# A change to a kernel

A Trainium2 kernel in Tile. Each change is traced through the code before it is run; then its result is given, and at the end why.

## The kernel

This version passes the check below. Parts that the changes do not touch are left out, as marked.

~~~python
from contextlib import ExitStack, nullcontext
import concourse.bass as bass
import concourse.tile as tile
from concourse import mybir
from concourse.masks import make_identity
from concourse._compat import with_exitstack
F32 = mybir.dt.float32
BF16 = mybir.dt.bfloat16
F32R = mybir.dt.float32r
AF = mybir.ActivationFunctionType
ALU = mybir.AluOpType
AX = mybir.AxisListType
P = 128
N_HEADS = 32
GROUP = 64
LN_EPS = 1e-5
RMS_EPS = 2.0**-23
MASKED = -3.0e38
@with_exitstack
def macaron_block(
    ctx: ExitStack,
    tc: tile.TileContext,
    x: bass.AP,
    wq_t: bass.AP,
    wk_t: bass.AP,
    wv_t: bass.AP,
    wo_t: bass.AP,
    w_gate_up: bass.AP,
    w_proj: bass.AP,
    out: bass.AP,
):
    nc = tc.nc
    B, T, D = x.shape
    FF = w_proj.shape[1]
    TB, DC, FC = T // P, D // P, FF // P
    DK = D // N_HEADS
    NG = P // 32
    const = ctx.enter_context(tc.tile_pool(name="const", bufs=1))
    small = ctx.enter_context(tc.tile_pool(name="small", bufs=4))
    dram = ctx.enter_context(tc.tile_pool(name="dram", bufs=1, space=bass.MemoryType.DRAM))
    ident = const.tile([P, P], F32, name="ident")
    make_identity(nc, ident)
    ident16 = const.tile([P, P], BF16, name="ident16")
    nc.vector.tensor_copy(ident16, ident)
    ones = const.tile([P, 1], F32, name="ones")
    nc.vector.memset(ones, 1.0)
    mhalf = const.tile([P, TB], F32, name="mhalf")
    nc.vector.memset(mhalf, -0.5)
    scale = 1.0 / float(DK) ** 0.5
    by_group = ident.rearrange("p (g r) -> p g r", r=32)
    half0 = const.tile([P, 1], F32, name="half0")
    half1 = const.tile([P, 1], F32, name="half1")
    at16 = const.tile([P, 1], F32, name="at16")
    at0 = const.tile([P, 1], F32, name="at0")
    nc.vector.tensor_reduce(half0, by_group[:, :, :DK], AX.XY, ALU.add)
    nc.vector.tensor_reduce(half1, by_group[:, :, DK:], AX.XY, ALU.add)
    nc.vector.tensor_reduce(at16, by_group[:, :, DK : DK + 1], AX.XY, ALU.add)
    nc.vector.tensor_reduce(at0, by_group[:, :, 0:1], AX.XY, ALU.add)
    scale0 = const.tile([P, 1], F32, name="scale0")
    scale1 = const.tile([P, 1], F32, name="scale1")
    nc.vector.tensor_scalar(scale0, half0, scale, None, ALU.mult)
    nc.vector.tensor_scalar(scale1, half1, scale, None, ALU.mult)
    window = const.tile([P, 2 * P], F32, name="window")
    nc.gpsimd.memset(window, 0.0)
    nc.gpsimd.affine_select(
        out=window, in_=window, compare_op=ALU.is_ge, fill=MASKED,
        base=P, pattern=[[-1, 2 * P]], channel_multiplier=1,
    )
    nc.gpsimd.affine_select(
        out=window, in_=window, compare_op=ALU.is_ge, fill=MASKED,
        base=0, pattern=[[1, 2 * P]], channel_multiplier=-1,
    )
# ... lines 73 to 78 stand in the diff
        return stack.enter_context(
            tc.tile_pool(name=name, bufs=bufs, space=space, reuse_waits="tile")
# ... lines 81 to 130 stand in the diff
        if split:
            xs = xspool.tile([P, 2, DC, T], F32R, tag="xs", name=f"xs_{name}")
        else:
            xs = xspool.tile([P, DC, T], F32, tag="xs", name=f"xs_{name}")
        mv = small.tile([P, TB, 2], F32, tag="mv", name=f"mv_{name}")
        rstd = small.tile([P, TB], F32, tag="nrstd", name=f"rstd_{name}")
        def statistics(t):
            st = small.tile([P, 6], F32, tag="st", name=f"st_{name}_{t}")
            nc.vector.bn_stats(st, xt[:, t, :])
            nc.vector.bn_aggr(mv[:, t, :], st)
            if t == TB - 1:
                var = small.tile([P, TB], F32, tag="nvar", name=f"var_{name}")
                nc.vector.tensor_scalar(var, mv[:, :, 1], LN_EPS, None, ALU.add)
                inv_sqrt(rstd, var)
        xns = {}
        def scaled(t):
            xns[t] = xnpool.tile([P, D], F32, tag="xn", name=f"xn_{name}_{t}")
            nc.vector.tensor_scalar(
                xns[t], xt[:, t, :], mv[:, t, 0:1], rstd[:, t : t + 1], ALU.subtract, ALU.mult
            )
        def transposed(t):
            xn = xns.pop(t)
            pt = psum.tile([P, DC, P], F32, tag=tag, name=f"ptn_{name}_{t}")
            for c in range(DC):
                nc.tensor.transpose(pt[:, c, :], xn[:, c * P : (c + 1) * P], ident)
            cols = slice(t * P, (t + 1) * P)
            if split:
                nc.scalar.copy(xs[:, 0, :, cols], pt)
                nc.vector.tensor_tensor(
                    xs[:, 1, :, cols], pt, xs[:, 0, :, cols].bitcast(F32), ALU.subtract
                )
            else:
# ... lines 163 to 306 stand in the diff
        xspool = pool(s, "xs_b", 2)
        xnpool = pool(s, "xn_b", 2)
        fixed = {
            name: pool(s, f"{name}_b", 1)
            for name in ("wv", "wq", "wk", "vones0", "negs", "wo", "vones1")
        }
        ring = pool(s, "ring_b", 4)
        probs = pool(s, "probs_b", 3)
        opool = pool(s, "o_b", 8)
        work = pool(s, "work_b", 3)
        ps_s = pool(s, "ps_s", 6, PSUM)
        ps_av = pool(s, "ps_av", 1, PSUM)
        ps_mm = pool(s, "ps_mm_b", 1, PSUM)
        xss, norms = {}, {}
        def row_loaded(b):
            xt = xpool.tile([P, TB, D], F32, tag="x", name=f"x_b{b}")
            nc.sync.dma_start(xt, rows_a[b])
            xss[b], *norms[b] = norm(xnpool, xspool, ps_s, "s", xt, False, f"b{b}")
        row_loaded(0)
        attn_w = {}
        for name, src in (("wv", wv_t), ("wq", wq_t), ("wk", wk_t), ("wo", wo_t)):
            attn_w[name] = fixed[name].tile([P, DC, D], F32, name=f"{name}_sb")
            nc.sync.dma_start(attn_w[name], src.rearrange("(c p) e -> p c e", p=P))
        vones = [
            fixed[f"vones{i}"].tile([P, TB, N_HEADS, 2 * DK], F32, name=f"vones{i}_sb")
            for i in range(2)
        ]
        negs = [fixed["negs"].tile([P, TB, P], F32, name=f"negs{i}") for i in range(2)]
        for tile_ in vones:
            nc.gpsimd.memset(tile_[:, :, :, DK:], 1.0)
        for tile_ in negs:
            nc.gpsimd.memset(tile_, 0.0)
        later, xrs = [], {}
        abTs, qs, ks, kz, pTs, avs, abs_, os_, oTs = {}, {}, {}, {}, {}, {}, {}, {}, {}
        NJ = DC
        units = B * NJ * TB
        def of(u):
            return u // TB // NJ, u // TB % NJ, u % TB
        def sum_of_products(name, pairs, done):
            space, tag = (ps_mm, "mm") if 0 <= u < units else (ps_s, "s")
            ps = space.tile([P, T], F32, tag=tag, name=name)
            for n, (lhs, rhs) in enumerate(pairs):
                nc.tensor.matmul(ps, lhs, rhs, start=(n == 0), stop=(n == len(pairs) - 1))
            done(ps)
        def project(w, b, j, done):
            cols = slice(j * P, (j + 1) * P)
            pairs = [(attn_w[w][:, k, cols], xss[b][:, k, :]) for k in range(DC)]
            sum_of_products(f"{w}_{b}_{j}", pairs, done)
        def queries(i):
            project("wq", i // NJ, i % NJ, lambda ps: queries_kept(i, ps))
        def queries_kept(i, ps):
            qs[i] = [ring.tile([P, T], F32, tag=f"q{h}", name=f"q{h}_{i}") for h in range(2)]
            nc.scalar.activation(qs[i][0], ps, AF.Copy, scale=scale0)
            nc.scalar.activation(qs[i][1], ps, AF.Copy, scale=scale1)
        def keys(i):
            project("wk", i // NJ, i % NJ, lambda ps: keys_kept(i, ps))
        def keys_kept(i, ps):
            ks[i] = ring.tile([P, T], F32, tag="k", name=f"k_{i}", bufs=3)
            nc.scalar.copy(ks[i], ps)
            kz[i] = {}
            later.extend([(i, 0, half0, at16), (i, 1, half1, at0)])
        def keys_of_head(i, h, kept, at):
            kz[i][h] = ring.tile([P, T], F32, tag=f"kz{h}", name=f"kz{h}_{i}")
            nc.gpsimd.tensor_scalar(kz[i][h], ks[i], kept, at, ALU.mult, ALU.add)
        def values(b, t):
            rows = slice(t * P, (t + 1) * P)
            pairs = [(xss[b][:, k, rows], attn_w["wv"][:, k, :]) for k in range(DC)]
            sum_of_products(
                f"wv_{b}_{t}", pairs,
                lambda ps: nc.vector.tensor_copy(
                    vones[b % 2][:, t, :, :DK], ps.rearrange("p (h d) -> p h d", d=DK)
                ),
            )
        def scores_tile(name):
            return [
                ps_s.tile([P, 2, 2 * P], F32, tag="s", name=f"{name}_{g}") for g in range(NG)
            ]
        def maxima(u):
            i, t = u // TB, u % TB
            n = 2 if t else 1
            at = slice((t + 1 - n) * P, (t + 1) * P)
            tiles = scores_tile(f"sm_{u}")
            for h in range(2):
                for g in range(NG):
                    r = slice(32 * g, 32 * g + 32)
                    nc.tensor.matmul(
                        tiles[g][:, h, : n * P], qs[i][h][r, t * P : (t + 1) * P], ks[i][r, at],
# ... lines 394 to 396 left out
            for g in range(NG):
                for h in range(2):
                    col = 32 * g + (DK if h == 0 else 0)
                    seen = work.tile([P, 2 * P], F32, tag="seen", name=f"seen_{u}_{g}_{h}", bufs=2)
                    nc.vector.tensor_tensor_reduce(
                        out=seen[:, : n * P], in0=tiles[g][:, h, : n * P],
                        in1=window[:, (2 - n) * P :], scale=-1.0, scalar=3.4e38,
                        op0=ALU.add, op1=ALU.min, accum_out=neg[:, t, col : col + 1],
                    )
        def subtract(i):
            pt = ps_s.tile([P, TB, P], F32, tag="s", name=f"neg_{i}")
            for t in range(TB):
                nc.tensor.transpose(pt[:, t, :], negs[i % 2][:, t, :], ident)
            flat = pt.rearrange("p t q -> p (t q)")
            for h, at in enumerate((at16, at0)):
                nc.vector.scalar_tensor_tensor(qs[i][h], flat, at, qs[i][h], ALU.mult, ALU.add)
        def probabilities(u):
            i, t = u // TB, u % TB
            n = min(2, TB - t)
            at = slice(t * P, (t + n) * P)
            tiles = scores_tile(f"sp_{u}")
            for h in range(2):
                for g in range(NG):
                    r = slice(32 * g, 32 * g + 32)
                    nc.tensor.matmul(
                        tiles[g][:, h, : n * P], kz[i][h][r, t * P : (t + 1) * P], qs[i][h][r, at],
# ... lines 423 to 425 left out
            for g in range(NG):
                under = pT[:, 2 * g : 2 * g + 2, : n * P]
                if g == 1:
                    nc.vector.tensor_scalar(
                        under, tiles[g][:, :, : n * P], -1.0, 0.0, ALU.mult, ALU.max
                    )
                else:
                    nc.scalar.activation(under, tiles[g][:, :, : n * P], AF.Relu, scale=-1.0)
            seen = pT[:, :, : n * P]
            nc.scalar.activation(seen, seen, AF.Exp, scale=-1.0)
            for m in range(n):
                half = pT[:, :, m * P : (m + 1) * P]
                sign = 1 if m == 0 else -1
                nc.gpsimd.affine_select(
                    out=half, in_=half, compare_op=ALU.is_ge, fill=0.0, base=0,
# ... lines 441 to 443 left out
        def weighted(u):
# ... lines 445 to 448 left out
            for h in range(2):
                blocks = [(t - 1, 1), (t, 0)] if t else [(t, 0)]
                for n, (block, m) in enumerate(blocks):
                    for g in range(NG):
                        nc.tensor.matmul(
# ... lines 454 to 456 left out
                            start=(n == 0), stop=(n == len(blocks) - 1),
                        )
            if t % 2 == 1:
                abs_[i] = work.tile([P, 2, 2, P], F32, tag="ab", name=f"ab_{u}", bufs=2)
                nc.scalar.copy(abs_[i], avs.pop(i))
        def turned(u):
            i, t = u // TB, u % TB
            pt = abTs[i] = ps_s.tile([P, 2, 2, P], F32, tag="s", name=f"abT_{u}")
            ab = abs_.pop(i)
            for m in range(2):
                for h in range(2):
                    nc.tensor.transpose(pt[:, m, h, :], ab[:, h, m, :], ident)
        def divided(u):
            i, t = u // TB, u % TB
            rows = abTs.pop(i).rearrange("p m h (g r) -> p (m h) g r", r=32)
            rden = small.tile([P, 4, NG, 1], F32, tag="rden", name=f"rden_{u}")
            nc.vector.reciprocal(rden, rows[:, :, :, DK : DK + 1])
            os_[i] = work.tile([P, 2, NG, 2, DK], F32, tag="o", name=f"o_{u}", bufs=2)
            for m in range(2):
                for h in range(2):
                    nc.vector.tensor_tensor(
                        os_[i][:, m, :, h, :], rows[:, 2 * m + h, :, :DK],
                        rden[:, 2 * m + h].to_broadcast([P, NG, DK]), ALU.mult,
                    )
        def turned_back(u):
            i, t = u // TB, u % TB
            if t == 1:
                oTs[i] = opool.tile([P, T], F32, tag="oT", name=f"oT_{i}")
            o = os_.pop(i)
            back = ps_s.tile([P, 2, P], F32, tag="s", name=f"oTp_{u}")
            for m in range(2):
                nc.tensor.transpose(
                    back[:, m, :], o[:, m].rearrange("p g h d -> p (g h d)"), ident
                )
            nc.scalar.copy(
                oTs[i][:, (t - 1) * P : (t + 1) * P], back.rearrange("p m q -> p (m q)")
            )
        def residual_loaded(b, t):
            xrs[b, t] = work.tile([P, D], F32, tag="xr", name=f"xr_{b}_{t}")
            nc.scalar.dma_start(xrs[b, t], rows_a[b][:, t, :])
        def output(b, t):
            xr = xrs.pop((b, t))
            rows = slice(t * P, (t + 1) * P)
            pairs = [(oTs[NJ * b + j][:, rows], attn_w["wo"][:, j, :]) for j in range(NJ)]
            def done(ps):
                nc.vector.tensor_tensor(xr, ps, xr, ALU.add)
                nc.sync.dma_start(rows_b[b][:, t, :], xr)
            sum_of_products(f"wo_{b}_{t}", pairs, done)
        AHEAD = 6
        row = NJ * TB
        engines = {
            mybir.EngineType.PE, mybir.EngineType.DVE, mybir.EngineType.Activation,
            mybir.EngineType.Pool,
        }
        s.enter_context(tc.manual_schedule(engines=engines))
        for u in range(-row - row // 2 - 2, units + row):
            i, t = u // TB, u % TB
            b, j = i // NJ, i % NJ
            if b == -2 and j == 2:
                with tc.high_priority():
                    if t == 0:
                        for block in range(TB):
                            norms[0][0](block)
                    for part in norms[0][1:]:
                        part(t)
            if 0 <= u < units:
                probabilities(u)
            if later:
                keys_of_head(*later.pop(0))
            if 0 <= u - 1 < units:
                weighted(u - 1)
            if t == 0 and 0 <= b - 1 < B:
# ... lines 529 to 531 left out
            if j in (1, 2) and 0 < b + 2 < B:
                norms[b + 2][j - 1](t)
            if 0 <= u - 1 + AHEAD < units and (u - 1 + AHEAD) % TB == TB - 1:
                subtract((u - 1 + AHEAD) // TB)
            if b == -1 and j >= 2 and t < 2:
                values(0, 2 * (j - 2) + t)
            if t == 0 and 0 < b + 1 < B:
                values(b + 1, j)
            if t == 1 and 0 <= b - 1 < B:
                output(b - 1, j)
            if t == 2 and 0 <= i + 3 < B * NJ:
                queries(i + 3)
            if t == 3 and 0 <= i + 3 < B * NJ:
                keys(i + 3)
            if j == 2 and 0 < b + 2 < B:
                norms[b + 2][2](t)
            if 0 <= u - 1 < units and (u - 1) % 2 == 1:
                turned(u - 1)
# ... lines 550 to 552 left out
            if j == 0 and t == 3 and 0 < b + 2 < B:
                row_loaded(b + 2)
        s.close()
    ffn_stage("a", lambda b: tokens(x, b), lambda b: rows_a[b], True)
    attention_stage()
    ffn_stage("c", lambda b: rows_b[b], lambda b: tokens(out, b), False)
def kernel(L0_attn_x, L0_attn_Wq, L0_attn_Wk, L0_attn_Wv, L0_attn_Wo, L0_ffn_w_gate_up, L0_ffn_w_proj):
# ... lines 560 to 563 left out
    arrays = {
        "x_dram": L0_attn_x,
        "wq_t_dram": np.asarray(L0_attn_Wq).T,
        "wk_t_dram": np.asarray(L0_attn_Wk).T,
        "wv_t_dram": np.asarray(L0_attn_Wv).T,
        "wo_t_dram": np.asarray(L0_attn_Wo).T,
# ... lines 570 to 573 left out
    args = [
        nc.dram_tensor(name, a.shape, mybir.dt.from_np(a.dtype), kind="ExternalInput").ap()
        for name, a in arrays.items()
    ]
    args.append(nc.dram_tensor("out_dram", arrays["x_dram"].shape, F32, kind="ExternalOutput").ap())
# ... lines 579 to 582 left out
~~~

## The check

Each version is built for the chip and then run in the instruction-level simulator with its race detector on. The run must end, and the outputs must be finite and agree with the reference within bounds. A version can fail by a data race, a semaphore race, a deadlock, NaN or inf, wrong values, a read of memory that it has not written, or a refusal by the build. The simulator fills memory that was never written with NaN and refuses most reads of bytes that still belong to an earlier tile. Tile gives a tile its slot at its first write; tiles of one tag take their slots in the order in which the code first writes them, while other ready work may be reordered; a deadlock over slots is found when the kernel is built.

## Change 1, to the kernel above

~~~diff
--- before.py
+++ after.py
@@ -73,6 +73,7 @@
     rows_a = [dram.tile([P, TB, D], F32, name=f"rows_a{b}") for b in range(B)]
     rows_b = [dram.tile([P, TB, D], F32, name=f"rows_b{b}") for b in range(B)]
     wgu_kept = [dram.tile([P, 2 * DC, P], F32, name=f"wgu_kept{c}") for c in range(FC)]
+    h_kept = [dram.tile([P, T], F32, name=f"h_kept{c}") for c in range(FC)]
     wp_kept = [dram.tile([P, 2, D], F32, name=f"wp_kept{u}") for u in range(FC // 2)]
     PSUM = bass.MemoryType.PSUM
     def pool(stack, name, bufs, space=bass.MemoryType.SB):
@@ -81,50 +82,65 @@
         )
     def tokens(hbm, b):
         return hbm[b].rearrange("(t p) d -> p t d", p=P)
-    def quantise(stage, ps_tr, src, dst, kept, blocks, name):
-        n0, n1 = src.shape[1], src.shape[2]
-        ng = n0 * n1 // GROUP
-        tiles = {}
-        def bf16(tag):
-            tiles[tag] = stage.tile([P, n0, n1], BF16, tag=f"q_{tag}", name=f"q_{tag}_{name}")
-            return tiles[tag]
+    class Quantised:
+        def __init__(self, stage, ps_tr, src, dst, kept, blocks, kind, name):
+            self.stage, self.ps_tr, self.src, self.dst, self.kept = stage, ps_tr, src, dst, kept
+            self.blocks, self.kind, self.name = blocks, kind, name
+            self.shape = [P, src.shape[1], src.shape[2]]
+            self.ahead = 2 if kind == "g" else 1
+            self.ng = src.shape[1] * src.shape[2] // GROUP
+        def bf16(self, tag, bufs=1):
+            return self.stage.tile(
+                self.shape, BF16, tag=f"q_{tag}", name=f"q_{tag}_{self.name}", bufs=bufs
+            )
+        @staticmethod
         def grouped(t):
             return t.rearrange("p a b -> p (a b)").rearrange("p (g e) -> p g e", e=GROUP)
-        def scales():
-            wf = stage.tile([P, n0, n1], F32, tag="wf", name=f"wf_{name}")
-            nc.sync.dma_start(wf, src)
-            mag = bf16("mag")
-            nc.scalar.activation(mag, wf, AF.Abs)
-            ssum = small.tile([P, ng], F32, tag="q_sum", name=f"qsum_{name}")
-            nc.vector.tensor_reduce(ssum, grouped(mag), AX.X, ALU.add)
-            sc = small.tile([P, ng], BF16, tag="q_sc", name=f"qsc_{name}")
-            nc.vector.tensor_scalar(sc, ssum, 1.0 / GROUP, 1e-8, ALU.mult, ALU.max)
-            nc.scalar.copy(grouped(bf16("step")), sc.unsqueeze(2).to_broadcast([P, ng, GROUP]))
-            nc.scalar.activation(bf16("sgn"), wf, AF.Sign)
-        def rest():
-            step, mag, sgn = (tiles[tag] for tag in ("step", "mag", "sgn"))
-            diff, keep = bf16("diff"), bf16("keep")
-            nc.vector.tensor_tensor(diff, step, mag, ALU.subtract)
-            nc.vector.tensor_tensor(keep, diff, mag, ALU.is_lt)
-            nc.vector.tensor_tensor(diff, mag, diff, ALU.add)
-            nc.vector.tensor_tensor(keep, keep, sgn, ALU.mult)
-            wt = mag
-            nc.vector.tensor_tensor(wt, diff, keep, ALU.mult)
-            pt = ps_tr.tile([P, len(blocks), P], BF16, tag="tr", name=f"ptq_{name}")
-            for n, (i, k) in enumerate(blocks):
-                nc.tensor.transpose(pt[:, n, :], wt[:, i, k * P : (k + 1) * P], ident16)
-            nc.scalar.copy(dst, pt)
-            nc.sync.dma_start(kept, dst.bitcast(F32))
-        return scales, rest
+        def load(self):
+            self.wf = self.stage.tile(self.shape, F32, tag="wf", name=f"wf_{self.name}", bufs=2)
+            nc.sync.dma_start(self.wf, self.src)
+        def magnitude_and_sign(self):
+            self.mag = self.bf16(f"mag_{self.kind}", self.ahead)
+            nc.scalar.activation(self.mag, self.wf, AF.Abs)
+            self.sgn = self.bf16(f"sgn_{self.kind}", self.ahead)
+            nc.scalar.activation(self.sgn, self.wf, AF.Sign)
+        def scales(self):
+            ssum = small.tile([P, self.ng], F32, tag="q_sum", name=f"qsum_{self.name}")
+            nc.vector.tensor_reduce(ssum, self.grouped(self.mag), AX.X, ALU.add)
+            self.sc = small.tile([P, self.ng], BF16, tag="q_sc", name=f"qsc_{self.name}")
+            nc.vector.tensor_scalar(self.sc, ssum, 1.0 / GROUP, 1e-8, ALU.mult, ALU.max)
+        def spread(self):
+            self.step = self.bf16(f"step_{self.kind}")
+            nc.scalar.copy(
+                self.grouped(self.step),
+                self.sc.unsqueeze(2).to_broadcast([P, self.ng, GROUP]),
+            )
+        def first_half(self):
+            self.diff, self.keep = self.bf16("diff"), self.bf16("keep")
+            nc.vector.tensor_tensor(self.diff, self.step, self.mag, ALU.subtract)
+            nc.vector.tensor_tensor(self.keep, self.diff, self.mag, ALU.is_lt)
+        def second_half(self):
+            nc.vector.tensor_tensor(self.diff, self.mag, self.diff, ALU.add)
+            nc.vector.tensor_tensor(self.keep, self.keep, self.sgn, ALU.mult)
+            self.wt = self.bf16("wt", 2)
+            nc.vector.tensor_tensor(self.wt, self.diff, self.keep, ALU.mult)
+        def turned(self):
+            pt = self.ps_tr.tile(
+                [P, len(self.blocks), P], BF16, tag="tr", name=f"ptq_{self.name}"
+            )
+            for n, (i, k) in enumerate(self.blocks):
+                nc.tensor.transpose(pt[:, n, :], self.wt[:, i, k * P : (k + 1) * P], ident16)
+            nc.scalar.copy(self.dst, pt)
+            nc.sync.dma_start(self.kept, self.dst.bitcast(F32))
     def quantise_gate_up(stage, ps_tr, wgu, c):
         src = w_gate_up.rearrange("(i c p) d -> c p i d", i=2, p=P)[c]
         blocks = [(i, k) for i in range(2) for k in range(DC)]
-        return quantise(stage, ps_tr, src, wgu[c], wgu_kept[c], blocks, f"gu{c}")
+        return Quantised(stage, ps_tr, src, wgu[c], wgu_kept[c], blocks, "g", f"gu{c}")
     def quantise_proj(stage, ps_tr, wp, u):
         src = w_proj.rearrange("(i p) h -> p i h", p=P)[:, :, 2 * P * u : 2 * P * (u + 1)]
         blocks = [(i, k) for k in range(2) for i in range(DC)]
         dst, kept = (t.rearrange("p k (i d) -> p (k i) d", d=P) for t in (wp[u], wp_kept[u]))
-        return quantise(stage, ps_tr, src, dst, kept, blocks, f"p{u}")
+        return Quantised(stage, ps_tr, src, dst, kept, blocks, "p", f"p{u}")
     def inv_sqrt(dst, src):
         nc.gpsimd.tensor_tensor(dst, src, mhalf, ALU.pow)
     def norm(xnpool, xspool, psum, tag, xt, split, name):
@@ -163,144 +179,272 @@
                 nc.scalar.copy(xs[:, :, cols], pt)
         return xs, statistics, scaled, transposed
     LAG = 2
-    def ffn(work, hpool, ps_acc, ps_mm, wgu, wp, xt, xs, name, chunk, ms=None):
-        ops = [ps_acc.tile([P, D], F32, tag="acc", name=f"o_{name}_{t}") for t in range(TB)]
-        sumsq = None if ms else work.tile([P, T], F32, tag="ss", name=f"ss_{name}", bufs=2)
-        hs = {}
-        for c in range(FC + LAG):
-            chunk(c)
-            if c < FC:
-                gu = []
-                for i in range(2):
-                    ps = ps_mm.tile([P, T], F32, tag="mm", name=f"gu_{name}_{c}_{i}")
-                    for k in range(DC):
-                        for s in range(2):
-                            nc.tensor.matmul(
-                                ps, wgu[c][:, i * DC + k, :], xs[:, s, k, :],
-                                start=(k == 0 and s == 0), stop=(k == DC - 1 and s == 1),
-                            )
-                    gu.append(ps)
-                sg = work.tile([P, T], F32, tag="w", name=f"sg_{name}_{c}")
-                nc.scalar.activation(sg, gu[0], AF.Silu)
-                h = work.tile([P, T], F32, tag="w", name=f"h_{name}_{c}")
-                nc.vector.tensor_tensor(h, gu[1], sg, ALU.mult)
-                hs[c] = hpool.tile([P, 2, T], F32R, tag="hs", name=f"hs_{name}_{c}")
-                nc.scalar.copy(hs[c][:, 0, :], h)
-                nc.vector.tensor_tensor(
-                    hs[c][:, 1, :], h, hs[c][:, 0, :].bitcast(F32), ALU.subtract
-                )
-                if ms:
-                    sq = work.tile([P, T], F32, tag="w", name=f"sq_{name}_{c}")
-                    nc.scalar.activation(sq, h, AF.Square)
-                    for t in range(TB):
-                        nc.tensor.matmul(
-                            ms[:, t : t + 1], sq[:, t * P : (t + 1) * P], ones,
-                            start=(c == 0 and t == 0), stop=(c == FC - 1 and t == TB - 1),
-                        )
-                elif c == 0:
-                    nc.gpsimd.tensor_tensor(sumsq, h, h, ALU.mult)
-                else:
-                    sq = work.tile([P, T], F32, tag="w", name=f"sq_{name}_{c}")
-                    nc.gpsimd.tensor_tensor(sq, h, h, ALU.mult)
-                    nc.gpsimd.tensor_tensor(sumsq, sumsq, sq, ALU.add)
-            if c >= LAG:
-                e = c - LAG
-                ht = hs.pop(e)
-                for t in range(TB):
-                    for s in range(2):
-                        nc.tensor.matmul(
-                            ops[t], ht[:, s, t * P : (t + 1) * P], wp[e // 2][:, e % 2, :],
-                            start=(e == 0 and s == 0), stop=(e == FC - 1 and s == 1),
-                        )
-        if not ms:
-            ms = ps_mm.tile([P, TB], F32, tag="mm", name=f"ms_{name}")
+    def ffn_stage(kind, source, target, first):
+        s = ExitStack()
+        EARLY = 11
+        wpools = [pool(s, f"weights0_{kind}", 1)]
+        xspools = [pool(s, f"xs0_{kind}", 1)]
+        xpool = pool(s, f"x_{kind}", 2)
+        xnpool = pool(s, f"xn_{kind}", 2)
+        wpools.append(pool(s, f"weights1_{kind}", 1))
+        xspools.append(pool(s, f"xs1_{kind}", 1))
+        wpool = pool(s, f"weights2_{kind}", 1)
+        hpool = pool(s, f"h_{kind}", 3)
+        work = pool(s, f"work_{kind}", 5)
+        if not first:
+            ps_tr = pool(s, f"ps_tr_{kind}", 2, PSUM)
+        ps_acc = pool(s, f"ps_acc_{kind}", 4, PSUM)
+        ps_mm = pool(s, f"ps_mm_{kind}", 2, PSUM)
+        if first:
+            ps_tr = pool(s, f"ps_tr_{kind}", 2, PSUM)
+        wgu = [
+            wpools[c >= EARLY].tile([P, 2 * DC, P], F32R, name=f"wgu_{kind}{c}")
+            for c in range(FC)
+        ]
+        wp = [wpool.tile([P, 2, D], F32R, name=f"wp_{kind}{u}") for u in range(FC // 2)]
+        xts, xss, norms = {}, {}, {}
+        def row_loaded(b):
+            xts[b] = xpool.tile([P, TB, D], F32, tag="x", name=f"x_{kind}{b}")
+            nc.sync.dma_start(xts[b], source(b))
+            xss[b], *norms[b] = norm(
+                xnpool, xspools[b % 2], ps_tr, "tr", xts[b], True, f"{kind}{b}"
+            )
+        def gate_or_up(b, c, i):
+            ps = ps_mm.tile([P, T], F32, tag="mm", name=f"gu_{kind}{b}_{c}_{i}")
+            for k in range(DC):
+                for part in range(2):
+                    nc.tensor.matmul(
+                        ps, wgu[c][:, i * DC + k, :], xss[b][:, part, k, :],
+                        start=(k == 0 and part == 0), stop=(k == DC - 1 and part == 1),
+                    )
+            return ps
+        def work_tile(what, b, c):
+            return work.tile([P, T], F32, tag="w", name=f"{what}_{kind}{b}_{c}")
+        def silu(b, c, gate):
+            sg = work_tile("sg", b, c)
+            nc.scalar.activation(sg, gate, AF.Silu)
+            return sg
+        def product(b, c, up, sg):
+            h = work_tile("h", b, c)
+            nc.vector.tensor_tensor(h, up, sg, ALU.mult)
+            return h
+        def high_term(b, c, h):
+            hs = hpool.tile([P, 2, T], F32R, tag="hs", name=f"hs_{kind}{b}_{c}")
+            nc.scalar.copy(hs[:, 0, :], h)
+            return hs
+        def low_term(h, hs):
+            nc.vector.tensor_tensor(hs[:, 1, :], h, hs[:, 0, :].bitcast(F32), ALU.subtract)
+        def outputs(b):
+            return [
+                ps_acc.tile([P, D], F32, tag="acc", name=f"o_{kind}{b}_{t}") for t in range(TB)
+            ]
+        def project(ops, e, hs):
+            for t in range(TB):
+                for part in range(2):
+                    nc.tensor.matmul(
+                        ops[t], hs[:, part, t * P : (t + 1) * P], wp[e // 2][:, e % 2, :],
+                        start=(e == 0 and part == 0), stop=(e == FC - 1 and part == 1),
+                    )
+        def sums_of(b, sumsq):
+            ms = ps_mm.tile([P, TB], F32, tag="mm", name=f"ms_{kind}{b}")
             for t in range(TB):
                 nc.tensor.matmul(
                     ms[:, t : t + 1], sumsq[:, t * P : (t + 1) * P], ones, start=True, stop=True
                 )
-        var = small.tile([P, TB], F32, tag="var", name=f"var_{name}")
-        nc.vector.tensor_scalar(var, ms, 1.0 / FF, RMS_EPS, ALU.mult, ALU.add)
-        rms = small.tile([P, TB], F32, tag="rstd", name=f"rms_{name}")
-        inv_sqrt(rms, var)
-        half = small.tile([P, TB], F32, tag="half", name=f"half_{name}")
-        nc.vector.tensor_scalar(half, rms, 0.5, None, ALU.mult)
-        for t in range(TB):
-            nc.vector.scalar_tensor_tensor(
-                xt[:, t, :], ops[t], half[:, t : t + 1], xt[:, t, :], ALU.mult, ALU.add
-            )
-    def ffn_stage(kind, source, target, first):
-        with ExitStack() as s:
-            EARLY = 11
-            wpools = [pool(s, f"weights0_{kind}", 1)]
-            xspools = [pool(s, f"xs0_{kind}", 1)]
-            xpool = pool(s, f"x_{kind}", 2)
-            xnpool = pool(s, f"xn_{kind}", 2)
-            wpools.append(pool(s, f"weights1_{kind}", 1))
-            xspools.append(pool(s, f"xs1_{kind}", 1))
-            wpool = pool(s, f"weights2_{kind}", 1)
-            hpool = pool(s, f"h_{kind}", 3)
-            work = pool(s, f"work_{kind}", 6)
-            if not first:
-                ps_tr = pool(s, f"ps_tr_{kind}", 2, PSUM)
-            ps_acc = pool(s, f"ps_acc_{kind}", 4, PSUM)
-            ps_mm = pool(s, f"ps_mm_{kind}", 2, PSUM)
-            if first:
-                ps_tr = pool(s, f"ps_tr_{kind}", 2, PSUM)
-            wgu = [
-                wpools[c >= EARLY].tile([P, 2 * DC, P], F32R, name=f"wgu_{kind}{c}")
-                for c in range(FC)
-            ]
-            wp = [wpool.tile([P, 2, D], F32R, name=f"wp_{kind}{u}") for u in range(FC // 2)]
-            xts, xss = {}, {}
-            def prepare(b):
-                xts[b] = xpool.tile([P, TB, D], F32, tag="x", name=f"x_{kind}{b}")
-                nc.sync.dma_start(xts[b], source(b))
-                xss[b], statistics, scaled, transposed = norm(
-                    xnpool, xspools[b % 2], ps_tr, "tr", xts[b], True, f"{kind}{b}"
+            return ms
+        def finish(b, ops, ms):
+            xt = xts[b]
+            var = small.tile([P, TB], F32, tag="var", name=f"var_{kind}{b}")
+            nc.vector.tensor_scalar(var, ms, 1.0 / FF, RMS_EPS, ALU.mult, ALU.add)
+            rms = small.tile([P, TB], F32, tag="rstd", name=f"rms_{kind}{b}")
+            inv_sqrt(rms, var)
+            half = small.tile([P, TB], F32, tag="half", name=f"half_{kind}{b}")
+            nc.vector.tensor_scalar(half, rms, 0.5, None, ALU.mult)
+            for t in range(TB):
+                nc.vector.scalar_tensor_tensor(
+                    xt[:, t, :], ops[t], half[:, t : t + 1], xt[:, t, :], ALU.mult, ALU.add
                 )
-                with tc.high_priority() if b == 0 else nullcontext():
+        def stored(b):
+            nc.scalar.dma_start(target(b), xts.pop(b))
+        def spread_norm(b, step, at):
+            if b >= B:
+                return
+            if step == at:
+                row_loaded(b)
+            for part, first_step in enumerate((at + 3, at + 8, at + 9)):
+                if first_step <= step < first_step + TB:
+                    norms[b][part](step - first_step)
+        def first_rows():
+            own = ExitStack()
+            ms = ps_tr.tile([P, TB], F32, tag="tr", name="ms_first")
+            stage = own.enter_context(tc.tile_pool(name="stage", bufs=1))
+            engines = {
+                mybir.EngineType.PE, mybir.EngineType.DVE, mybir.EngineType.Activation,
+            }
+            own.enter_context(tc.manual_schedule(engines=engines))
+            g = [quantise_gate_up(stage, ps_tr, wgu, c) for c in range(FC)]
+            pr = [quantise_proj(stage, ps_tr, wp, u) for u in range(FC // 2)]
+            order = [g[0], g[1], pr[0]]
+            for c in range(FC):
+                order += g[c + 2 : c + 3]
+                if c % 2 == 1:
+                    order += pr[(c + 1) // 2 : (c + 1) // 2 + 1]
+            waiting = list(order)
+            def begun(tile_):
+                tile_.magnitude_and_sign()
+                if waiting:
+                    waiting.pop(0).load()
+            def normed(b, t):
+                if t < TB:
+                    norms[b][1](t)
+                if t >= 1:
+                    norms[b][2](t - 1)
+            row_loaded(0)
+            waiting.pop(0).load()
+            waiting.pop(0).load()
+            row_loaded(1)
+            for t in range(TB):
+                norms[0][0](t)
+            begun(g[0])
+            g[0].scales()
+            g[0].spread()
+            for t in range(TB + 1):
+                normed(0, t)
+                if t == 1:
+                    begun(g[1])
+                if t == 2:
+                    g[0].first_half()
+            g[0].second_half()
+            g[0].turned()
+            g[1].scales()
+            g[1].spread()
+            begun(pr[0])
+            ops = outputs(0)
+            sumsq = work.tile([P, T], F32, tag="ss", name="ss_second", bufs=1)
+            hs, square = {}, None
+            for c in range(FC + LAG):
+                u, odd, d = c // 2, c % 2 == 1, c - LAG
+                if c < FC:
+                    gate0 = gate_or_up(0, c, 0)
+                    up0 = gate_or_up(0, c, 1)
+                    if c + 2 < FC:
+                        begun(g[c + 2])
+                    sg0 = silu(0, c, gate0)
+                    if c + 1 < FC:
+                        g[c + 1].first_half()
+                        g[c + 1].second_half()
+                    if odd and u + 1 < FC // 2:
+                        begun(pr[u + 1])
+                    h0 = product(0, c, up0, sg0)
+                    if c + 1 < FC:
+                        g[c + 1].turned()
+                    hs[c] = high_term(0, c, h0)
+                    if odd:
+                        pr[u].first_half()
+                    else:
+                        pr[u].scales()
+                if c == FC + 1:
+                    project(ops, d, hs.pop(d))
+                if d >= 0:
+                    gate1 = gate_or_up(1, d, 0)
+                    up1 = gate_or_up(1, d, 1)
+                if c < FC:
+                    low_term(h0, hs[c])
+                    sq0 = work_tile("sq", 0, c)
+                    nc.scalar.activation(sq0, h0, AF.Square)
+                    if c + 2 < FC:
+                        g[c + 2].scales()
+                if d >= 0:
+                    sg1 = silu(1, d, gate1)
+                if c < FC:
+                    if not odd:
+                        pr[u].spread()
+                    if c + 2 < FC:
+                        g[c + 2].spread()
+                if c == FC + 1:
+                    finish(0, ops, ms)
+                if d >= 0:
+                    h1 = product(1, d, up1, sg1)
+                    nc.sync.dma_start(h_kept[d], h1)
+                    square = sumsq if d == 0 else work_tile("sq", 1, d)
+                    nc.scalar.activation(square, h1, AF.Square)
+                if c < FC:
+                    if odd:
+                        pr[u].second_half()
                     for t in range(TB):
-                        statistics(t)
+                        nc.tensor.matmul(
+                            ms[:, t : t + 1], sq0[:, t * P : (t + 1) * P], ones,
+                            start=(c == 0 and t == 0), stop=(c == FC - 1 and t == TB - 1),
+                        )
+                if c == 0:
                     for t in range(TB):
-                        scaled(t)
-                        transposed(t)
-            prepare(0)
-            for b in range(B):
-                with ExitStack() as own:
-                    stage, ms, name = None, None, f"{kind}{b}"
-                    if b == 0 and first:
-                        ms = ps_tr.tile([P, TB], F32, tag="tr", name="ms_first")
-                        stage = own.enter_context(tc.tile_pool(name="stage", bufs=2))
-                        order, parts = [], []
-                        for c in range(FC):
-                            order.append(("gu", c))
-                            if c >= LAG and c % 2 == 0:
-                                order.append(("p", (c - LAG) // 2))
-                        order.append(("p", FC // 2 - 1))
-                        for n, (what, k) in enumerate(order):
-                            if what == "gu":
-                                scales, rest = quantise_gate_up(stage, ps_tr, wgu, k)
-                            else:
-                                scales, rest = quantise_proj(stage, ps_tr, wp, k)
-                            parts.insert(max(2 * n - 1, 0), scales)
-                            parts.append(rest)
-                    def quantised(what):
-                        while len(order) * 2 - len(parts) < 2 * order.index(what) + 3 and parts:
-                            parts.pop(0)()
-                    def chunk(c):
-                        if b == 0 and first:
-                            if c < FC:
-                                quantised(("gu", c))
-                            if c >= LAG:
-                                quantised(("p", (c - LAG) // 2))
-                        elif b == 0 and c < FC:
-                            nc.sync.dma_start(wgu[c].bitcast(F32), wgu_kept[c])
-                            if c % 2 == 0:
-                                nc.sync.dma_start(wp[c // 2].bitcast(F32), wp_kept[c // 2])
-                        if c == FC // 2 and b + 1 < B:
-                            prepare(b + 1)
-                    ffn(work, hpool, ps_acc, ps_mm, wgu, wp, xts[b], xss.pop(b), name, chunk, ms)
-                nc.scalar.dma_start(target(b), xts.pop(b))
+                        norms[1][0](t)
+                if c == 1:
+                    for t in range(TB + 1):
+                        normed(1, t)
+                if not odd and u:
+                    pr[u - 1].turned()
+                if 0 <= d < FC - 1:
+                    project(ops, d, hs.pop(d))
+                if d >= 1:
+                    nc.vector.tensor_tensor(sumsq, sumsq, square, ALU.add)
+            ms = sums_of(1, sumsq)
+            ops = outputs(1)
+            kept = {}
+            for e in range(-2, FC):
+                if e + 2 < FC:
+                    kept[e + 2] = work_tile("back", 1, e + 2)
+                    nc.sync.dma_start(kept[e + 2], h_kept[e + 2])
+                if e >= 0:
+                    ht = high_term(1, e, kept[e])
+                    low_term(kept.pop(e), ht)
+                    project(ops, e, ht)
+                if e == 1:
+                    stored(0)
+                spread_norm(2, e, 2)
+            finish(1, ops, ms)
+            own.close()
+        def row(b):
+            ops = outputs(b)
+            sumsq = work.tile([P, T], F32, tag="ss", name=f"ss_{kind}{b}", bufs=1)
+            hs = {}
+            for c in range(FC + LAG):
+                if not first and b == 0 and c < FC:
+                    nc.sync.dma_start(wgu[c].bitcast(F32), wgu_kept[c])
+                    if c % 2 == 0:
+                        nc.sync.dma_start(wp[c // 2].bitcast(F32), wp_kept[c // 2])
+                spread_norm(b + 1, c, 3)
+                if c < FC:
+                    gate = gate_or_up(b, c, 0)
+                    up = gate_or_up(b, c, 1)
+                    sg = silu(b, c, gate)
+                    h = product(b, c, up, sg)
+                    hs[c] = high_term(b, c, h)
+                    low_term(h, hs[c])
+                    if c == 0:
+                        nc.gpsimd.tensor_tensor(sumsq, h, h, ALU.mult)
+                    else:
+                        sq = work_tile("sq", b, c)
+                        nc.gpsimd.tensor_tensor(sq, h, h, ALU.mult)
+                        nc.gpsimd.tensor_tensor(sumsq, sumsq, sq, ALU.add)
+                if c >= LAG:
+                    project(ops, c - LAG, hs.pop(c - LAG))
+            finish(b, ops, sums_of(b, sumsq))
+            stored(b)
+        if first:
+            first_rows()
+            stored(1)
+        else:
+            row_loaded(0)
+            with tc.high_priority():
+                for part in norms[0]:
+                    for t in range(TB):
+                        part(t)
+            row(0)
+            row(1)
+        for b in range(2, B):
+            row(b)
+        s.close()
     def attention_stage():
         s = ExitStack()
         xpool = pool(s, "x_b", 2)
~~~

### Trace

1. The hunks, in order.
- `h_kept`: FC new DRAM tiles [P, T].
- `quantise` becomes the class `Quantised`. Stage tags are now `wf` (2 slots), `q_mag_g`, `q_sgn_g` (`self.ahead` slots), `q_mag_p`, `q_sgn_p` (likewise), `q_step_g`, `q_step_p`, `q_diff`, `q_keep` (1) and `q_wt` (2).
- `quantise_gate_up` passes kind "g" and `quantise_proj` kind "p".
- `ffn` and the old `ffn_stage` are replaced by small helpers plus `first_rows`, `row` and `spread_norm`. `work` drops from 6 slots to 5 and `ss` from 2 to 1. `first_rows` runs rows 0 and 1 under `tc.manual_schedule` for PE, DVE and Activation, with `ms` in tag `tr`.

2. Sizes. `DK` is D/32, and the gate/up and projection sources share the `wf` tag. The attention code puts [P, T] and [P, 2, 2P] tiles in single PSUM banks, which fits T = 512 and TB = 4; D = 512 gives DC = 4 and DK = 16. FC is even and above 11. A "g" stage tile is then [P, 2, 512] and a "p" tile [P, 4, 256], 1024 elements each.

3. Does SBUF grow? The old stage held two each of `wf` (4 KiB) and five bf16 tags (2 KiB), 28 KiB. The new one holds wf 8, mag_g 4, sgn_g 4, step_g 2, mag_p 2, sgn_p 2, step_p 2, diff 2, keep 2 and wt 4, 32 KiB. `work` loses one 2 KiB `w` slot and one 2 KiB `ss` slot. The net is 28 to 32 with 4 returned, so no growth. PSUM stays at 2 + 4 + 2 = 8 banks.

4. Are weights loaded before `begun` reads `self.wf`? `order` is g0, g1, pr0, g2, g3, pr1, g4, g5, pr2 and so on. Two loads come first, then each `begun` loads the tile two places on. The `begun` calls run g0, g1, pr0, then c=0: g2; c=1: g3, pr1; c=2: g4; c=3: g5, pr2. At c=FC-3 they are g[FC-1] and pr[FC/2-1], the last. The two sequences agree, and the load of entry n+2 needs the slot whose reads `begun` of entry n has just issued. This closes at `waiting.pop(0).load()`.

5. The `q_mag_g` slots. `self.ahead = 2 if kind == "g" else 1` gives two. `begun(g[c + 2])` at trip c needs the slot of g[c]. The last read of g[c].mag is in `g[c].second_half()`, issued at trip c-1 (or before the loop for g0). Every earlier DVE item depends on Activation work already issued, so the "g" side does not block.

6. The `q_mag_p` slots: one. pr0.mag is written by `begun(pr[0])` before the loop. Its readers on DVE are `pr[u].scales()` at c=0, then `pr[u].first_half()` (`self.step, self.mag` and `self.diff, self.mag`) and `pr[u].second_half()` (`nc.vector.tensor_tensor(self.diff, self.mag, self.diff, ALU.add)`), both at c=1. pr0.sgn is likewise read in `second_half`. The slot is released only after that `second_half`.

7. When is the next "p" tile written? At c=1, u=0, odd: `if odd and u + 1 < FC // 2: begun(pr[u + 1])`, so `nc.scalar.activation(self.mag, self.wf, AF.Abs)` for pr1 is issued at c=1. That is ahead in the code of both `pr[0].first_half()` and `pr[0].second_half()`. The question is whether Activation can stand there until DVE reaches pr0's `second_half`.

8. Activation's order at c=1: Abs and Sign of g3, `silu(0, 1)`, Abs of pr1 (waits for the `q_mag_p` slot), Sign of pr1, the copy in `g[2].turned()`, then `high_term(0, 1, h0)` writing `hs[1][:, 0, :]`.

9. DVE's order at c=1: `g[2].first_half()`, `g[2].second_half()`, `product(0, 1)`, `pr[0].first_half()`, `low_term(h0, hs[1])`, `g[3].scales()`, then `pr[0].second_half()`. At this trip d = -1, so no row-1 items lie between.
- `product` needs `sg0`, which Activation issued before the blocked Abs, so DVE passes it.
- `pr[0].first_half()` needs `q_step_p`, spread at c=0, so DVE passes it as well.
- `low_term` reads `hs[:, 0, :].bitcast(F32)`, which `high_term` writes on Activation behind the Abs of pr1.

10. The cycle: Abs(pr1) waits for the release of pr0.mag; the release waits for `pr[0].second_half()`; that stands behind `low_term(h0, hs[1])` on DVE; `low_term` waits for `high_term`; and `high_term` stands behind Abs(pr1) on Activation. Could a reorder break it? Both engines are listed in `own.enter_context(tc.manual_schedule(engines=engines))`, which holds their code order. The Trainium skill also gives the ScalarE and VectorE queues as strict FIFO, so the chip cannot overtake either. Could a second slot exist? The pool is `tc.tile_pool(name="stage", bufs=1)` and `bufs=self.ahead` is 1 for "p". Nothing opens the cycle.

11. The remaining rings, briefly.
- `hs` has 3 slots and is popped at c+2, so hs[c-3] is projected before hs[c] is written.
- `w` has 5 slots and six tiles per full trip (sg0, h0, sq0, sg1, h1, sq1). The reads of the tile five earlier come before each, for example those of sg0, by `product`, before sq1, and of the previous sq1, added at the end of the trip before, before h1.
- `ms` keeps one `tr` bank from c=0 until `finish(0, ops, ms)` at c=FC+1. The last projection of row 0 is issued before that `finish`, through `if c == FC + 1: project(...)`.
- `h_kept[d]` is written by DMA from `h1` for every d from 0 to FC-1 before the read-back loop, and Tile tracks the DRAM tile.

12. Forecast. The single-slot `q_mag_p` ring closes a wait cycle between Activation and DVE at trip c=1. It is certain on any schedule that keeps the manual order, and it appears while slots are allotted, before any simulated access could race or give a wrong value. No refusal for space or operands was found ahead of it. The version should fail with a deadlock found at build.

Verdict before the run: it deadlocks (chance of passing: 4 in 100).

### Result

The version deadlocked.

~~~text
DeadlockException: Deadlock detected!
Tile x_a2_2178 (needed by I-2179, InstDMACopy from kernel.py::208) is waiting for a slot of tag 'x' of pool 'x_a' (bufs=2); all of that tag's slots are held by x_a0_216, x_a1_225.
Tile q_mag_p_p1_452 (needed by I-453, InstActivation from kernel.py::104) is waiting for a slot of tag 'q_mag_p' of pool 'stage' (bufs=1); all of that tag's slots are held by q_mag_p_p0_324.
Tile wf_gu5_456 (needed by I-457, InstDMACopy from kernel.py::101) is waiting for a slot of tag 'wf' of pool 'stage' (bufs=2); all of that tag's slots are held by wf_gu4_440, wf_p1_357.
If the tiles on a line above must be live at the same time, raise bufs= for their tag or give some of them another tag.
  line 723, in kernel: with tile.TileContext(nc) as tc:
~~~

## Trying a fix

Steps 6 to 10 found it: q_mag_p_p1_452 waits at line 104 for the single q_mag_p slot of q_mag_p_p0_324. wf_gu5_456 is loaded behind it, and x_a2_2178 only later. The next "p" tile must begin after `pr[u].second_half()`; moving the call needs no more SBUF.

~~~diff
--- before.py
+++ after.py
@@ -334,6 +334,4 @@
                         g[c + 1].first_half()
                         g[c + 1].second_half()
-                    if odd and u + 1 < FC // 2:
-                        begun(pr[u + 1])
                     h0 = product(0, c, up0, sg0)
                     if c + 1 < FC:
@@ -372,4 +370,6 @@
                     if odd:
                         pr[u].second_half()
+                        if u + 1 < FC // 2:
+                            begun(pr[u + 1])
                     for t in range(TB):
                         nc.tensor.matmul(
~~~

Both engines now issue the last readers of pr[u].mag and pr[u].sgn, with all they need, before Activation reaches the next Abs and Sign. The load order stays g[c + 2], then pr[u + 1], and scales() still comes a trip later. Slot counts and space do not change. The remaining risk is a fault in the later rows or stage "c" that the deadlock hid; the printed rings show none, so a pass is likely. Chance of passing: 86 in 100.

The patched version passed the check.

The run confirms that the wait cycle is gone and that no fault hid behind it; the patched version was not run on a chip. The patch cures the fault for the check. It gives up issuing pr[u + 1]'s Abs and Sign before `product(0, c, up0, sg0)`. Two slots for kind "p" in `self.ahead` would take 4 KiB more, which SBUF does not have here. The forecast's "Both engines now issue the last readers" is false: `second_half()` runs on DVE alone.

## Why change 1 failed

The deciding rule, that a tile waits for its slot until the holder is released, is in the message; the pinned order is in the code. Before the change, `stage` had `bufs=2`, so the `mag` written by the next `scales()` ahead of the current `rest()` had a second slot, and `ffn_stage` had no `tc.manual_schedule` to pin Activation and DVE.

On a chip. The build stops while the instructions are being ordered, so no program exists and nothing reaches a chip.

The trace in hindsight. Step 10 decided it, from the orders in steps 8 and 9, and these hold. The message also bears out step 4's load order: `begun` of pr1 loads gu5, and gu4 and p1 are the two holders.

Step 2's sizes are inferred, not printed, and the finding does not rest on them. The patched version bears out step 11 for its order: the `hs`, `w`, `ms` and `h_kept` uses stand there and pass. The trace named no second fault, and the run showed none.

To carry over. When a loop under a manual schedule writes a tile of a tag whose slots are all taken, find every last use of the tile whose slot it needs. Check that none of these uses, and nothing queued before them, waits for the new write or for work queued behind it. With one slot that tile is the one before; with n slots one of the n tiles that hold them must be released.
